# A change to a kernel

A Trainium2 kernel in raw Bass. Each change is traced through the code before it is run; then its result is given, and at the end why.

## The inputs

From the reference program:

~~~python
kernel_name = 'mk_vit_tower_cls_d2_tok_img512_r4_6244b1'
~~~

The reference program's inputs, by name, type and shape:

~~~text
x: float32 [32, 3, 64, 64]
cls_tok: float32 [1, 1, 128]
L0_tok_W: float32 [128, 768]
L0_tok_b: float32 [128]
L0_attn_wq: complex64 [8, 16, 16]
L0_attn_wk: complex64 [8, 16, 16]
L0_attn_wv: complex64 [8, 16, 16]
L0_attn_w1: complex64 [128, 128]
L0_attn_w2: complex64 [128, 128]
L0_attn_gn_scale: float32 [128]
L0_attn_gn_bias: float32 [128]
L0_ffn_gate_w: float32 [8, 128]
L0_ffn_gate_b: float32 [8]
L0_ffn_sw1: float32 [2, 512, 128]
L0_ffn_sb1: float32 [2, 512]
L0_ffn_sw2: float32 [2, 128, 512]
L0_ffn_sb2: float32 [2, 128]
L0_ffn_rw1: float32 [8, 512, 128]
L0_ffn_rb1: float32 [8, 512]
L0_ffn_rw2: float32 [8, 128, 512]
L0_ffn_rb2: float32 [8, 128]
L1_attn_w_qkv: float32 [128, 1536]
L1_attn_b_qkv: float32 [1536]
L1_attn_th1: float32 [8, 8]
L1_attn_th2: float32 [8, 8]
L1_attn_w_out: float32 [512, 128]
L1_attn_b_out: float32 [128]
L1_ffn_Wg: float32 [128, 32]
L1_ffn_W1: float32 [32, 128, 128]
L1_ffn_b1: float32 [32, 128]
L1_ffn_W2: float32 [32, 128, 128]
L1_ffn_b2: float32 [32, 128]
~~~

## The kernel

This version passes the check below. Parts that the changes do not touch are left out, as marked.

~~~python
from contextlib import ExitStack
import numpy as np
import concourse.bass as bass
from concourse import mybir
F32 = mybir.dt.float32
I32 = mybir.dt.int32
U32 = mybir.dt.uint32
F32R = mybir.dt.float32r
BF16 = mybir.dt.bfloat16
ALU = mybir.AluOpType
ACT = mybir.ActivationFunctionType
AX = mybir.AxisListType
B, S, D = 32, 17, 128
T = B * S
IMGS = 7
GT = IMGS * S
G = -(-T // GT)
KC = 6
H, E16 = 8, 16
EA, FF, FC = 10, 512, 4
NS = 2
ER = EA - NS
WR = 2 * ER + NS
DH = 64
HALF = T // 2
HC = 4
EM = 32
CAP = int(np.ceil(1.25 * 2 * T / EM))
SLOTS = CAP + CAP % 2
CHUNK = 8
QS = EM // CHUNK
CW = CHUNK * SLOTS
PAIR = 2 * SLOTS
FAR = 64
TURN_BANK = (5, 5, 5, 0)
RSQRT_SEED = 0x5F3759DF
V_BANKS = (4, 7, 3, 6)
EPS = 1e-5
def rows(g):
    return min(GT, T - g * GT)
def cols(g):
    return slice(g * GT, g * GT + rows(g))
def build(nc, dram, out):
    with ExitStack() as ctx:
        def sb(name, shape, dt=F32):
            return ctx.enter_context(nc.sbuf_tensor(name, shape, dt))
        def sb_in(scope, name, shape, dt=F32):
            return scope.enter_context(nc.sbuf_tensor(name, shape, dt))
        def sem(name):
            return ctx.enter_context(nc.semaphore(name))
        ps = ctx.enter_context(nc.psum_tensor("ps", [128, 8, 512], F32))
        ident = sb("ident", [128, 128])
# ... lines 53 to 73 left out
        before = sb("before", [GT, GT], BF16)
# ... lines 75 to 128 left out
        with ExitStack() as retention:
# ... lines 130 to 134 left out
            gn_scale = sb_in(retention, "gn_scale", [GT, D])
            gn_bias = sb_in(retention, "gn_bias", [GT, D])
            decay = sb_in(retention, "decay", [GT, 4, 2, GT])
            kT = sb_in(retention, "kT", [128, 2, T])
            qab = sb_in(retention, "qab", [128, 4, T])
            vg = sb_in(retention, "vg", [GT, G, 3 * D])
            sd = sb_in(retention, "sd", [GT, 2, 4, 2, 2, GT])
            y = sb_in(retention, "y", [GT, G, D])
            yc = sb_in(retention, "yc", [GT, G, D])
            gate = sb_in(retention, "gate", [GT, G, D])
            gate_s = sb_in(retention, "gate_s", [GT, G, D])
            gate_o = sb_in(retention, "gate_o", [GT, G, D])
            gn_sum = sb_in(retention, "gn_sum", [GT, G * H])
            gn_rstd = sb_in(retention, "gn_rstd", [GT, G * H])
            gn_tmp = sb_in(retention, "gn_tmp", [GT, G * H])
            zT = sb_in(retention, "zT", [128, T])
            sign = sb_in(retention, "sign", [128, 1])
            embed_ind = sb_in(retention, "embed_ind", [2, GT])
            embed_rows = sb_in(retention, "embed_rows", [2, D])
        with ExitStack() as hidden0:
            hid = sb_in(hidden0, "hid", [128, 2, FC, T])
            hid_hi = sb_in(hidden0, "hid_hi", [128, 2, FC, T], F32R)
            hid_lo = sb_in(hidden0, "hid_lo", [128, 2, FC, T], F32R)
            xT_hi = sb_in(hidden0, "xT_hi", [128, T], F32R)
            xT_lo = sb_in(hidden0, "xT_lo", [128, T], F32R)
# ... lines 160 to 189 left out
        rstd_ready = sem("rstd_ready")
        stats_ready = sem("stats_ready")
        aggr_ready = sem("aggr_ready")
        xn_turned = sem("xn_turned")
        xT_ready = sem("xT_ready")
        proj_done = sem("proj_done")
        proj_out = sem("proj_out")
        vg_done = sem("vg_done")
        vg_out = sem("vg_out")
        s_done = sem("s_done")
        s_out = sem("s_out")
        y_done = sem("y_done")
        y_out = sem("y_out")
        gexp_ready = sem("gexp_ready")
        gexp1_ready = sem("gexp1_ready")
        grecip_ready = sem("grecip_ready")
        pool_step = sem("pool_step")
        gates_ready = sem("gates_ready")
        z_ready = sem("z_ready")
        z_turned = sem("z_turned")
        zT_ready = sem("zT_ready")
        ret_done = sem("ret_done")
        logits_done = sem("logits_done")
        shifted = sem("shifted")
        exp_ready = sem("exp_ready")
# ... lines 215 to 281 left out
        def here(eng, *names):
            for n in names:
                eng.wait_ge(loaded[n], 16)
        def halves(ap):
            return ap.rearrange("p (a n) -> p a n", a=2)
        @blk.sync
        def _(sp):
            def load(name, dst, src):
                sp.dma_start(dst, src).then_inc(loaded[name], 16)
            load("patch_w", patch_w[:], dram["patch_w"])
            for c in range(KC):
# ... lines 293 to 339 left out
        def _(pool):
            def load(name, dst, src):
                pool.dma_start(dst, src).then_inc(loaded[name], 16)
            nc.gpsimd.memset(h[:, G - 1, :], 0.0)
            nc.gpsimd.memset(vg[:, G - 1, :], 0.0)
# ... lines 345 to 350 left out
            nc.gpsimd.memset(minus_half[:], -0.5)
            nc.gpsimd.memset(w_rows[:].bitcast(F32), 1.0).then_inc(zeroed, 1)
            load("embed_rows", embed_rows[:], dram["embed_rows"])
            load("embed_ind", embed_ind[:], dram["embed_ind"])
# ... lines 355 to 357 left out
            def rstd(nth):
                for g in range(G):
                    pool.wait_ge(var_ready, nth * G + g + 1)
                    nc.gpsimd.tensor_tensor(ln_rstd[:, g:g + 1], ln_var[:, g:g + 1], minus_half[:],
                                            ALU.pow).then_inc(rstd_ready, 1)
            pool.wait_ge(zeroed, 1)
            rstd(0)
            load("pair_sel", pair_sel[:], dram["pair_sel"])
            load("before", before[:], dram["before"])
            load("ones", ones[:], dram["ones"])
            pool.wait_ge(gexp_ready, 1)
            nc.gpsimd.tensor_scalar(gate[:], gate[:], 1.0, None, ALU.add).then_inc(gexp1_ready, 1)
            pool.wait_ge(grecip_ready, 1)
            nc.gpsimd.tensor_tensor(gate[:], gate[:], vg[:, :, 2 * D:3 * D], ALU.mult).then_inc(pool_step, 1)
            pool.wait_ge(pool_step, 1)
            here(pool, "gn_scale", "gn_bias")
            nc.gpsimd.tensor_tensor(gate_s[:], gate[:], gn_scale[:].unsqueeze(1).to_broadcast([GT, G, D]),
                                    ALU.mult).then_inc(gates_ready, 1)
            nc.gpsimd.tensor_tensor(gate_o[:], gate[:], gn_bias[:].unsqueeze(1).to_broadcast([GT, G, D]),
                                    ALU.mult).then_inc(gates_ready, 1)
            def split_w1(e, slot, w_use, reuse):
                pool.wait_ge(w1_loaded[slot], w_use)
                if reuse:
                    pool.wait_ge(up_done, e * FC - FC)
                nc.gpsimd.tensor_tensor(w1_hi[slot][:], w1_slot[slot][:], one[:].to_broadcast([128, FF]),
                                        ALU.mult).then_inc(w1_hi_ready, 1)
                pool.wait_ge(w1_hi_ready, e + 1)
                nc.gpsimd.tensor_tensor(w1_lo[slot][:], w1_slot[slot][:], w1_hi[slot][:].bitcast(F32),
                                        ALU.subtract).then_inc(w1_split, 1)
            def split_w2(e, slot, w_use, spent):
                pool.wait_ge(w2_loaded[slot], w_use)
                if spent is not None:
                    pool.wait_ge(down_done, spent)
                nc.gpsimd.tensor_tensor(w2_hi[slot][:], w2_slot[slot][:],
                                        one[:].unsqueeze(2).to_broadcast([128, FC, D]), ALU.mult).then_inc(w2_hi_ready, 1)
                pool.wait_ge(w2_hi_ready, e + 1)
                nc.gpsimd.tensor_tensor(w2_lo[slot][:], w2_slot[slot][:], w2_hi[slot][:].bitcast(F32),
                                        ALU.subtract).then_inc(w2_split, 1)
            for e in range(2):
                split_w1(e, e, 16, False)
                split_w2(e, e, 16, None)
            here(pool, "own_sel")
            nc.gpsimd.tensor_copy(pick_row[:], own_sel[:].unsqueeze(2).to_broadcast([WR, ER, 128])
                                  ).then_inc(pick_ready, 1)
            here(pool, "th1", "th2", "sel_m")
            nc.gpsimd.tensor_tensor(mix_w[:].rearrange("p h g m -> p (h g) m"),
                                    th1[:].unsqueeze(2).to_broadcast([GT, H * H, S]),
                                    sel_m[:].unsqueeze(1).to_broadcast([GT, H * H, S]),
                                    ALU.mult).then_inc(mixw_ready, 1)
            nc.gpsimd.tensor_tensor(mix2_w[:].rearrange("p c h m -> p (c h) m"),
                                    th2[:].rearrange("p c h -> p (c h)").unsqueeze(2).to_broadcast([HC * S, 2 * H, S]),
                                    sel_m[0:HC * S].unsqueeze(1).to_broadcast([HC * S, 2 * H, S]),
                                    ALU.mult).then_inc(mixw_ready, 1)
            rstd(1)
            for p in range(2):
                pool.wait_ge(hid_hi_ready, p + 1)
                nc.gpsimd.tensor_tensor(hid_lo[:, 0, 2 * p:2 * p + 2, :], hid[:, 0, 2 * p:2 * p + 2, :],
                                        hid_hi[:, 0, 2 * p:2 * p + 2, :].bitcast(F32),
                                        ALU.subtract).then_inc(hid_lo0_ready, 1)
            split_w1(2, 0, 32, True)
            split_w1(3, 1, 32, True)
            split_w2(2, 0, 32, 2)
            with pool.Fori(0, (EA - 4) // 2) as k:
                split_w1(k * 2 + 4, 0, k * 16 + 48, True)
                split_w2(k * 2 + 3, 1, k * 16 + 32, k * 4 + 6)
                split_w1(k * 2 + 5, 1, k * 16 + 48, True)
# ... lines 424 to 426 left out
            rstd(3)
            pool.wait_ge(xn_ready, 4 * G)
            nc.gpsimd.memset(buf[:, :, CW:], 0.0)
            nc.gpsimd.memset(mhid[:], 0.0).then_inc(gaps_zero, 1)
            pool.wait_ge(x_split, 1)
            nc.gpsimd.tensor_tensor(x_lo[:], xn[:], x_hi[:].bitcast(F32), ALU.subtract).then_inc(x_split, 1)
        @blk.scalar
        def _(act):
            def turn_out(layer):
                for g in range(G):
                    act.wait_ge(xn_turned, layer * G + g + 1)
                    nc.scalar.copy(xT[:, cols(g)], ps[:, TURN_BANK[layer] + g % 3, 0:rows(g)]).then_inc(xT_ready, 1)
            turn_out(0)
            here(act, "sign")
            for u in range(6):
# ... lines 442 to 444 left out
                if kind == 0:
                    nc.scalar.copy(halves(kT[:, j, :]), src).then_inc(proj_out, 1)
                elif kind == 1:
                    nc.scalar.activation(halves(qab[:, 2 * j, :]), src, ACT.Copy,
                                         scale=sign[:, 0:1]).then_inc(proj_out, 1)
                else:
                    nc.scalar.mul(halves(qab[:, 2 * j + 1, :]), src, -1.0).then_inc(proj_out, 1)
            act.wait_ge(zeroed, 1)
            for g in range(G):
                act.wait_ge(vg_done, g + 1)
                nc.scalar.copy(vg[0:rows(g), g, :], ps[0:rows(g), 4 + g % 4, 0:3 * D]).then_inc(vg_out, 1)
            act.wait_ge(vg_out, G)
            nc.scalar.activation(gate[:], vg[:, :, 2 * D:3 * D], ACT.Exp, scale=-1.0).then_inc(gexp_ready, 1)
            for g in range(G):
                act.wait_ge(y_done, g + 1)
                own = ps[0:rows(g), 4 + 2 * (g % 2):6 + 2 * (g % 2), :].rearrange("p b c -> p (b c)")
                for hh in range(H):
                    last = nc.scalar.copy(y[0:rows(g), g, hh * E16:(hh + 1) * E16],
                                          own[:, hh * (D + E16):hh * (D + E16) + E16])
                last.then_inc(y_out, 1)
            for g in range(G):
                act.wait_ge(z_turned, g + 1)
                nc.scalar.copy(zT[:, cols(g)], ps[:, 5 + g % 2, 0:rows(g)]).then_inc(zT_ready, 1)
            turn_out(1)
            act.wait_ge(shifted, 1)
            nc.scalar.activation(probs[:, :, 0:ER], probs[:, :, 0:ER], ACT.Exp).then_inc(exp_ready, 1)
            def gelus(e, parity, split=None, spent=None):
                for c in range(FC):
                    act.wait_ge(up_done, e * FC + (c + 1))
                    if split is not None and c % 2 == 0:
                        act.wait_ge(split[0], split[1] + c // 2)
                    nc.scalar.activation(halves(hid[:, parity, c]), ps[:, 2 * (c % 2):2 * (c % 2) + 2, 0:HALF],
# ... lines 477 to 485 left out
            for g in range(G):
                act.wait_ge(w_turned, g + 1)
                nc.scalar.copy(w_rowsT[:, cols(g)], ps[0:WR, 4 + g % 4, 0:rows(g)]).then_inc(wT_ready, 1)
            gelus(1, 1)
            gelus(2, 0, (hid_lo0_ready, 1), 2)
# ... lines 491 to 526 left out
            turn_out(3)
            nc.scalar.copy(x_hi[:], xn[:]).then_inc(x_split, 1)
            act.wait_ge(shifted, 2)
            nc.scalar.activation(probs[:], probs[:], ACT.Exp).then_inc(exp_ready, 1)
            for g in range(G):
                act.wait_ge(w_turned, G + g + 1)
                nc.scalar.copy(slotT[:, cols(g)], ps[0:EM, 3 + g % 4, 0:rows(g)]).then_inc(wT_ready, 1)
            def gathered(q):
                act.wait_ge(gather_done, q + 1)
                nc.scalar.copy(buf[:, q % 2, 0:CW], ps[:, 0, 0:CW]).then_inc(buf_ready, 1)
            gathered(0)
            for g in range(G):
                act.wait_ge(w_turned, 2 * G + g + 1)
                nc.scalar.copy(weightT[0:EM, cols(g)], ps[0:EM, 3 + g % 4, 0:rows(g)]).then_inc(wT_ready, 1)
            here(act, "moe_b1")
            for q in range(QS):
# ... lines 543 to 553 left out
                act.wait_ge(mdown_done, q + 1)
                nc.scalar.copy(o_hi[:, q], ps[0:PAIR, 3, :]).then_inc(mout_hi, 1)
            act.wait_ge(combined, QS)
            nc.scalar.copy(halves(yT[:]), ps[:, 6:8, 0:HALF]).then_inc(yT_ready, 1)
        @blk.vector
        def _(dve):
            steps = [0]
            def step(ins):
                steps[0] += 1
                ins.then_inc(dve_step, 1)
                dve.wait_ge(dve_step, steps[0])
            def rsqrt(out_, var, tmp):
                step(nc.vector.tensor_scalar(out_.bitcast(I32), var.bitcast(I32), -0.5, float(RSQRT_SEED),
                                             ALU.mult, ALU.add))
                for _ in range(3):
                    step(nc.vector.tensor_tensor(tmp, out_, out_, ALU.mult))
                    step(nc.vector.scalar_tensor_tensor(tmp, tmp, -0.5, var, ALU.mult, ALU.mult))
                    step(nc.vector.scalar_tensor_tensor(out_, tmp, 1.5, out_, ALU.add, ALU.mult))
            def stats(nth, g):
                dve.wait_ge(h_joined, nth * G + g + 1)
                nc.vector.bn_stats(bn[:, g, :], h[:, g, :]).then_inc(stats_ready, 1)
            def aggregate(nth, g):
                dve.wait_ge(stats_ready, nth * G + g + 1)
                nc.vector.bn_aggr(mv[:, g, :], bn[:, g, :]).then_inc(aggr_ready, 1)
            def variance(nth, g):
                dve.wait_ge(aggr_ready, nth * G + g + 1)
                nc.vector.tensor_scalar(ln_var[:, g:g + 1], mv[:, g, 1:2], EPS, None,
                                        ALU.add).then_inc(var_ready, 1)
            def normalise(nth, g):
                dve.wait_ge(rstd_ready, nth * G + g + 1)
                nc.vector.tensor_scalar(xn[:, g, :], h[:, g, :], mv[:, g, 0:1], ln_rstd[:, g:g + 1],
                                        ALU.subtract, ALU.mult).then_inc(xn_ready, 1)
            def layernorm(nth, join):
                for t in range(G + 4):
                    if t < G:
                        join(t).then_inc(h_joined, 1)
                    for late, piece in ((1, stats), (2, aggregate), (3, variance), (4, normalise)):
                        if 0 <= t - late < G:
                            piece(nth, t - late)
            def top2(n_experts, nth):
# ... lines 594 to 596 left out
                nc.vector.tensor_tensor(p, p, r_max[:].unsqueeze(2).to_broadcast(shape),
                                        ALU.subtract).then_inc(shifted, 1)
                dve.wait_ge(exp_ready, nth)
                step(nc.vector.tensor_reduce(r_sum[:], p, AX.X, ALU.add))
# ... lines 601 to 615 left out
                                              second[:, :, 0:n_experts], ALU.add)
                if nth == 2:
                    ins.then_inc(picked_ready, 1)
                    dve.wait_ge(picked_ready, 1)
                else:
                    step(ins)
            dve.wait_ge(zeroed, 1)
            def embedded(g):
                dve.wait_ge(embed_done, g + 1)
                return nc.vector.tensor_copy(h[0:rows(g), g, :], ps[0:rows(g), g, 0:D])
            layernorm(0, embedded)
            here(dve, "decay")
            for g in range(G):
                n = rows(g)
                if g >= 2:
                    dve.wait_ge(y_done, g - 1)
                for r in range(4):
                    u = 4 * g + r
                    dve.wait_ge(s_done, u + 1)
                    src = ps[0:n, u % 4, 0:4 * GT].rearrange("p (j a n) -> p j a n", j=2, a=2)[:, :, :, 0:n]
                    nc.vector.tensor_tensor(sd[0:n, g % 2, r, :, :, 0:n], src,
                                            decay[0:n, r, :, 0:n].unsqueeze(2).to_broadcast([n, 2, 2, n]),
                                            ALU.mult).then_inc(s_out, 1)
                if g == 1:
                    dve.wait_ge(gexp1_ready, 1)
                    nc.vector.reciprocal(gate[:], gate[:]).then_inc(grecip_ready, 1)
            per_head = [GT, G * H, E16]
            y_h = y[:].rearrange("p g (h e) -> p (g h) e", h=H)
            yc_h = yc[:].rearrange("p g (h e) -> p (g h) e", h=H)
            dve.wait_ge(y_out, G)
            step(nc.vector.tensor_reduce(gn_sum[:], y_h, AX.X, ALU.add))
            step(nc.vector.tensor_scalar(gn_sum[:], gn_sum[:], 1.0 / E16, None, ALU.mult))
            step(nc.vector.tensor_tensor(yc_h, y_h, gn_sum[:].unsqueeze(2).to_broadcast(per_head), ALU.subtract))
            step(nc.vector.tensor_tensor(y[:], yc[:], yc[:], ALU.mult))
            step(nc.vector.tensor_reduce(gn_sum[:], y_h, AX.X, ALU.add))
            step(nc.vector.tensor_scalar(gn_sum[:], gn_sum[:], 1.0 / E16, EPS, ALU.mult, ALU.add))
            rsqrt(gn_rstd[:], gn_sum[:], gn_tmp[:])
            step(nc.vector.tensor_tensor(yc_h, yc_h, gn_rstd[:].unsqueeze(2).to_broadcast(per_head), ALU.mult))
            dve.wait_ge(gates_ready, 2)
            step(nc.vector.tensor_tensor(yc[:], yc[:], gate_s[:], ALU.mult))
            nc.vector.tensor_tensor(yc[:], yc[:], gate_o[:], ALU.add).then_inc(z_ready, 1)
            def retained(g):
                n = rows(g)
                dve.wait_ge(ret_done, g + 1)
                return nc.vector.tensor_tensor(h[0:n, g, :], ps[0:n, g, 0:D], h[0:n, g, :], ALU.add)
            layernorm(1, retained)
            for g in range(G):
                dve.wait_ge(xT_ready, G + g + 1)
                step(nc.vector.tensor_copy(xT_hi[:, cols(g)], xT[:, cols(g)]))
                nc.vector.tensor_tensor(xT_lo[:, cols(g)], xT[:, cols(g)], xT_hi[:, cols(g)].bitcast(F32),
                                        ALU.subtract).then_inc(xT_split, 1)
            n = rows(G - 1)
            here(dve, "gate_b", "iota")
# ... lines 669 to 677 left out
            nc.vector.tensor_tensor(w_rows[:, :, ER:2 * ER], weight[:, :, 0:ER],
                                    w_rows[:, :, 0:ER].bitcast(F32), ALU.subtract).then_inc(weight_ready, 1)
            def low(e, parity, p):
                dve.wait_ge(hid_hi_ready, e * 2 + (p + 1))
                nc.vector.tensor_tensor(hid_lo[:, parity, 2 * p:2 * p + 2, :], hid[:, parity, 2 * p:2 * p + 2, :],
                                        hid_hi[:, parity, 2 * p:2 * p + 2, :].bitcast(F32),
                                        ALU.subtract).then_inc(hid_lo_ready, 1)
            def spread_weights(first, last_):
                for x in range(first, last_):
                    dve.wait_ge(w_all_done, x + 1)
                    nc.vector.tensor_copy(halves(w_all[:, x, :]), ps[:, 6:8, 0:HALF]).then_inc(w_all_out, 1)
            def combine0(e, parity):
                for a in range(2):
                    half = slice(a * HALF, (a + 1) * HALF)
                    dve.wait_ge(down_done, e * 2 + (3 + a))
                    nc.vector.tensor_tensor(scaled[:, half], ps[:, 6 - 2 * parity + a, 0:HALF],
                                            w_all[:, bass.ds(e - NS, 1), half].rearrange("p a n -> p (a n)"),
                                            ALU.mult).then_inc(scaled_ready, 1)
                    dve.wait_ge(scaled_ready, e * 2 + (a - 3))
                    nc.vector.tensor_tensor(acc[:, half], acc[:, half], scaled[:, half],
                                            ALU.add).then_inc(down_used, 1)
            spread_weights(0, 2)
            low(1, 1, 0)
# ... lines 701 to 724 left out
            def experts_joined(g):
                n = rows(g)
                dve.wait_ge(acc_turned, g + 1)
                return nc.vector.tensor_tensor(h[0:n, g, :], ps[0:n, g, 0:D], h[0:n, g, :],
                                               ALU.add)
# ... lines 730 to 733 left out
            def values_out(g):
                n = rows(g)
                dve.wait_ge(v_done, g + 1)
                nc.vector.tensor_tensor(v1[0:n, g, :], ps[0:n, V_BANKS[g % 4], :], b_v[0:n, :],
                                        ALU.add).then_inc(v_out, 1)
            def mask_dots(g):
                n = rows(g)
                if g >= 2:
                    dve.wait_ge(mix_done, g - 1)
                for p in range(2):
                    dve.wait_ge(dots_done, 2 * g + p + 1)
                    src = ps[0:n, p, 0:4 * GT].rearrange("p (c n) -> p c n", c=4)[:, :, 0:n]
                    nc.vector.tensor_tensor(dots_m[0:n, g % 2, p, :, 0:n], src,
                                            block_scaled[0:n, 0:n].unsqueeze(1).to_broadcast([n, 4, n]),
                                            ALU.mult).then_inc(dots_out, 1)
# ... lines 749 to 753 left out
            for i in range(G + 3):
# ... lines 755 to 757 left out
                if i < G:
# ... lines 759 to 762 left out
                    nc.vector.tensor_tensor(sm_e[0:n, i % 2], mixed,
                                            sm_max[0:n, i % 2].unsqueeze(2).to_broadcast([n, H, S]),
                                            ALU.subtract).then_inc(mix_read, 1)
                if i < G:
                    dve.wait_ge(sme_ready, i + 1)
# ... lines 768 to 829 left out
            def onehots(q, g):
                if q >= QS:
                    return
                m = rows(g)
                if q >= 2:
                    dve.wait_ge(wrow_done, q - 1)
                nc.vector.tensor_tensor(
                    disp[0:m, q % 2, g].rearrange("p (e c) -> p e c", e=CHUNK),
                    slots[0:m, g, q * CHUNK:(q + 1) * CHUNK].unsqueeze(2).to_broadcast([m, CHUNK, SLOTS]),
                    slot_row[0:m].unsqueeze(1).to_broadcast([m, CHUNK, SLOTS]),
                    ALU.is_equal).then_inc(onehot_ready, 1)
# ... lines 841 to 846 left out
            nc.vector.tensor_tensor(w_hl[:, :, CHUNK:2 * CHUNK], w_q, w_hl[:, :, 0:CHUNK].bitcast(F32),
                                    ALU.subtract).then_inc(w_split, 1)
            def slot_weights(q):
                dve.wait_ge(wrow_done, q + 1)
                if q >= 2:
                    dve.wait_ge(wcast_done, q - 1)
                nc.vector.tensor_tensor(
                    wrow[:, q % 2].rearrange("p (e c) -> p e c", e=CHUNK),
                    ps[0:2 * CHUNK, 2, 0:CW].rearrange("p (e c) -> p e c", e=CHUNK),
                    own_row[:].unsqueeze(2).to_broadcast([2 * CHUNK, CHUNK, SLOTS]),
                    ALU.mult).then_inc(wrow_ready, 1)
            def backs(q, units):
                for u in range(8 * q + units[0], 8 * q + units[1]):
                    dve.wait_ge(spread_done, u + 1)
                    if q >= 2:
                        dve.wait_ge(combined, q - 1)
                    nc.vector.tensor_scalar(halves(back[:, (u // 2) % 8, :])[:, u % 2],
                                            ps[0:PAIR, 4 + u % 2, 0:HALF],
                                            slot_col[:, 0:1], None, ALU.is_equal).then_inc(back_ready, 1)
            def low_out(q):
                dve.wait_ge(mout_hi, q + 1)
                nc.vector.tensor_tensor(o_lo[:, q], ps[0:PAIR, 3, :], o_hi[:, q].bitcast(F32),
                                        ALU.subtract).then_inc(mout_lo, 1)
            dve.wait_ge(gaps_zero, 1)
            onehots(1, 0)
# ... lines 872 to 910 left out
            for g in range(G):
                n = rows(g)
                dve.wait_ge(y_turned, g + 1)
                nc.vector.scalar_tensor_tensor(ymoe[0:n, g, :], ps[0:n, g, 0:D], kept[0:n, g:g + 1],
                                               h[0:n, g, :], ALU.mult, ALU.add).then_inc(result_ready, 1)
        @blk.tensor
        def _(pe):
            def mm(out_, lhsT, rhs, first=True, last=True):
                return nc.tensor.matmul(out_, lhsT, rhs, start=first, stop=last)
            def turn(ready, base, src, turned, evacuated, after=False, bank=5, banks=2, groups=range(G), between=None):
                for g in groups:
                    n = rows(g)
                    pe.wait_ge(ready, base[g])
                    if g >= banks or after:
                        pe.wait_ge(evacuated[0], evacuated[1] + max(g + 1 - banks, 0))
                    nc.tensor.transpose(ps[0:src.shape[2], bank + g % banks, 0:n], src[0:n, g, :],
                                        ident[0:n, 0:n]).then_inc(turned, 1)
                    if between is not None and g >= 1:
                        between(g - 1)
            def turn_tokens(layer, groups=range(G), between=None):
                turn(xn_ready, [layer * G + g + 1 for g in range(G)], xn, xn_turned, (xT_ready, layer * G),
                     bank=TURN_BANK[layer], banks=3, groups=groups, between=between)
# ... lines 933 to 939 left out
            for g in range(G):
                n = rows(g)
                mm(ps[0:n, g, 0:D], patchesT[:, KC - 1, cols(g)], patch_w[:, KC - 1, :], False, False)
                mm(ps[0:n, g, 0:D], embed_ind[:, 0:n], embed_rows[:], False, True).then_inc(embed_done, 1)
            here(pe, "ident")
            turn_tokens(0)
# ... lines 946 to 957 left out
            def scores(g):
                n = rows(g)
                for r in range(4):
                    u = 4 * g + r
                    if u >= 4:
                        pe.wait_ge(s_out, u - 3)
                    dst = ps[0:n, u % 4, 0:4 * GT].rearrange("p (j a n) -> p j a n", j=2, a=2)
                    for j in range(2):
                        last = mm(dst[:, j, :, 0:n], kT[32 * r:32 * r + 32, j, cols(g)],
                                  qab[32 * r:32 * r + 32, 2 * j:2 * j + 2, cols(g)])
                    last.then_inc(s_done, 1)
            def retain(g):
                n = rows(g)
                pe.wait_ge(s_out, 4 * g + 4)
                if g >= 2:
                    pe.wait_ge(y_out, g - 1)
                for hh in range(H):
                    r, j = hh % 4, hh // 4
                    dst = ps[0:n, 4 + 2 * (g % 2) + j, r * D:(r + 1) * D]
                    mm(dst, sd[0:n, g % 2, r, j, 0, 0:n], vg[0:n, g, 0:D], True, False)
                    last = mm(dst, sd[0:n, g % 2, r, j, 1, 0:n], vg[0:n, g, D:2 * D], False, True)
                last.then_inc(y_done, 1)
            pe.wait_ge(proj_out, 6)
            scores(0)
            pe.wait_ge(vg_out, G)
            for g in range(1, G):
                scores(g)
                retain(g - 1)
            retain(G - 1)
            turn(z_ready, [1] * G, yc, z_turned, (zT_ready, 0))
            here(pe, "w_ret_out")
            for g in range(G):
                n = rows(g)
                pe.wait_ge(zT_ready, g + 1)
                mm(ps[0:n, g, 0:D], zT[:, cols(g)], w_ret_out[:]).then_inc(ret_done, 1)
            def logits(layer, g, bank, w):
                n_e = w.shape[1]
                pe.wait_ge(xT_ready, layer * G + g + 1)
                mm(ps[0:rows(g), bank, g * n_e:(g + 1) * n_e], xT[:, cols(g)], w[:]).then_inc(logits_done, 1)
            here(pe, "gate_w")
            turn_tokens(1, between=lambda g: logits(1, g, 4, gate_w))
            logits(1, G - 1, 4, gate_w)
            def up(e, slot, peeled_first=False, after_chunk=None):
                pe.wait_ge(w1_split, e + 1)
                for c in range(FC):
# ... lines 1003 to 1010 left out
                    if after_chunk is not None:
                        after_chunk(c)
            def down(e, slot, pair, used=None, first=True, final=True, first_expert=False, after_half=None):
                pe.wait_ge(w2_split, e + 1)
                for a in range(2):
# ... lines 1016 to 1030 left out
            def all_weights(x):
                if x >= 1:
                    pe.wait_ge(w_all_out, x)
                for a in range(2):
                    last = mm(ps[:, 6 + a, 0:HALF], pick_row[:, x, :], w_rowsT[:, a * HALF:(a + 1) * HALF])
                last.then_inc(w_all_done, 1)
# ... lines 1037 to 1046 left out
            for a in range(2):
                mm(ps[:, 4 + a, 0:HALF], b2_rows[:], w_rowsT[:, a * HALF:(a + 1) * HALF].bitcast(F32),
                   False, True).then_inc(down_done, 1)
            up(3, 1)
            pe.wait_ge(w_all_out, ER)
# ... lines 1052 to 1058 left out
            for g in range(G):
                pe.wait_ge(down_used, 2 * (EA - 1) - (1 if (g + 1) * GT <= HALF else 0))
                nc.tensor.transpose(ps[0:rows(g), g, 0:D], acc[:, cols(g)],
                                    ident[:]).then_inc(acc_turned, 1)
            turn_tokens(2)
            here(pe, "w_qkv", "w_out")
# ... lines 1065 to 1072 left out
            def values(g):
                if g >= len(V_BANKS):
                    pe.wait_ge(v_out, g - len(V_BANKS) + 1)
                mm(ps[0:rows(g), V_BANKS[g % 4], :], xT[:, cols(g)], w_qkv[:, 2 * H * DH:]).then_inc(v_done, 1)
            pe.wait_ge(qk_out, 8)
            pe.wait_ge(mixw_ready, 2)
            def dots(g):
                n = rows(g)
                if g >= 1:
                    pe.wait_ge(dots_out, 2 * g)
                for c in range(4):
                    for p in range(2):
                        last = mm(ps[0:n, p, c * GT:c * GT + n], k1T[64 * p:64 * p + 64, c, cols(g)],
                                  qT[64 * p:64 * p + 64, c, cols(g)])
                        if c == 3:
                            last.then_inc(dots_done, 1)
            def mix(g):
                n = rows(g)
                pe.wait_ge(dots_out, 2 * g + 2)
                if g >= 1:
                    pe.wait_ge(mix_read, g)
                for hh in range(H):
                    last = mm(ps[0:n, 2, 0:H * S], dots_m[0:n, g % 2, hh % 2, hh // 2, 0:n],
                              mix_w[0:n, hh].rearrange("p g m -> p (g m)"), hh == 0, hh == H - 1)
                last.then_inc(mix_done, 1)
            def turn_probs(g):
                n = rows(g)
                pe.wait_ge(smp_ready, g + 1)
                if g >= 1:
                    pe.wait_ge(attn_ready, 2 * g)
                flat = sm_p[0:n, g % 2].rearrange("p h m -> p (h m)")
                for c in range(2):
                    last = nc.tensor.transpose(ps[0:HC * S, 5, c * 128:c * 128 + n],
                                               flat[:, c * HC * S:(c + 1) * HC * S], ident[0:n, 0:n])
                last.then_inc(p_turned, 1)
            def mix2(g):
                n = rows(g)
                pe.wait_ge(pT_ready, g + 1)
                for c in range(2):
                    last = mm(ps[0:n, 5, 0:H * S], pT[:, g % 2, c, 0:n],
                              mix2_w[:, c].rearrange("p h m -> p (h m)"), c == 0, c == 1)
                last.then_inc(mix2_done, 1)
            def turn_attn(g):
                n = rows(g)
                for p in range(2):
                    pe.wait_ge(attn_ready, 2 * g + p + 1)
                    if g >= 1:
                        pe.wait_ge(attnT_ready, 2 * g + p - 1)
                    elif p == 0:
                        pe.wait_ge(v_out, G)
                    for i in range(4):
                        last = nc.tensor.transpose(ps[0:n, 4 + 3 * p, i * GT:i * GT + n],
                                                   attn[0:n, g % 2, 4 * p + i, 0:n], ident[0:n, 0:n])
                    last.then_inc(attn_turned, 1)
            def attend(g):
                n = rows(g)
                pe.wait_ge(attnT_ready, 2 * g + 2)
                if g >= 1:
                    pe.wait_ge(ao_ready, g)
                for hh in range(H):
                    last = mm(ps[64 * (hh % 2):64 * (hh % 2) + 64, 3, (hh // 2) * GT:(hh // 2) * GT + n],
                              v1[0:n, g, hh * DH:(hh + 1) * DH], attnT[0:n, g % 2, hh // 4, hh % 4, 0:n])
                last.then_inc(pv_done, 1)
            def project(g):
                n = rows(g)
                pe.wait_ge(ao_ready, g + 1)
                if g >= 1:
                    pe.wait_ge(h_joined, 3 * G + g)
                for c in range(4):
                    last = mm(ps[0:n, 6, 0:D], aoT[:, g % 2, c, 0:n], w_out[:, c, :], c == 0, c == 3)
                last.then_inc(proj1_done, 1)
# ... lines 1144 to 1197 left out
            def weight_rows(q):
                if q >= 1:
                    pe.wait_ge(mhid_ready, q)
                for g in range(G):
                    n = rows(g)
                    last = mm(ps[0:2 * CHUNK, 2, 0:CW], w_hl[0:n, g * QS + q, :], disp[0:n, q % 2, g, :],
                              g == 0, g == G - 1)
                last.then_inc(wrow_done, 1)
            def moe_up(q, part):
                if part == 0:
                    pe.wait_ge(buf_ready, q + 1)
                    pe.wait_ge(gaps_zero, 1)
                    if q >= 1:
                        pe.wait_ge(relu_ready, 2 * q)
                for e in range(4 * part, 4 * part + 4):
                    last = mm(ps[:, 1, e * SLOTS:(e + 3) * SLOTS], m1[:, q * CHUNK + e, :],
                              buf[:, q % 2, e * SLOTS:(e + 3) * SLOTS])
                if part == 1:
                    last.then_inc(mup_done, 1)
            def weight_cast(q):
                pe.wait_ge(wrow_ready, q + 1)
                mm(ps[:, 2, 0:CW], ones_r[:], wrow[:, q % 2, :]).then_inc(wcast_done, 1)
            def moe_down(q, part):
                if part == 0:
                    pe.wait_ge(mhid_ready, q + 1)
                    if q >= 1:
                        pe.wait_ge(mout_lo, q)
                for p in (2 * part, 2 * part + 1):
                    for half in range(2):
                        last = mm(ps[0:PAIR, 3, p * D:(p + 1) * D],
                                  mhid[:, q, p, half * SLOTS:half * SLOTS + PAIR],
                                  m2[:, q * CHUNK + 2 * p + half, :], half == 0, half == 1)
                if part == 1:
                    last.then_inc(mdown_done, 1)
            def spread(u):
                if u >= 2:
                    pe.wait_ge(back_ready, u - 1)
                mm(ps[0:PAIR, 4 + u % 2, 0:HALF], pair_sel[:, u // 2, :],
                   slotT[:, (u % 2) * HALF:(u % 2 + 1) * HALF]).then_inc(spread_done, 1)
            def combine(q, part):
                if part == 0:
                    pe.wait_ge(mout_lo, q + 1)
                    pe.wait_ge(back_ready, 8 * q + 8)
                for p in (2 * part, 2 * part + 1):
                    for o in (o_hi, o_lo):
                        for a in range(2):
                            last = mm(ps[:, 6 + a, 0:HALF], o[:, q, p * D:(p + 1) * D],
                                      back[:, (4 * q + p) % 8, a * HALF:(a + 1) * HALF], False,
                                      q == QS - 1 and p == 3 and o is o_lo)
                if part == 1:
                    last.then_inc(combined, 1)
# ... lines 1249 to 1288 left out
def lay_out(i):
# ... lines 1290 to 1300 left out
    def parts(w):
        return w.view(f).reshape(*w.shape, 2)
# ... lines 1303 to 1305 left out
    for hh in range(H):
# ... lines 1307 to 1319 left out
    at = np.arange(GT)
# ... lines 1321 to 1349 left out
    a["slot_col"] = np.tile(c, 2)[:, None]
    a["pair_sel"] = (np.arange(EM)[:, None, None] == 2 * np.arange(EM // 2)[:, None] +
                     np.arange(PAIR) // SLOTS).astype(f)
    a["own_row"] = np.tile(np.eye(CHUNK, dtype=f), (2, 1))
# ... lines 1354 to 1358 left out
def kernel(**inputs):
    import concourse.bacc as bacc
    from concourse.bass_utils import run_bass_kernel_spmd
    arrays = lay_out({k: np.ascontiguousarray(v) for k, v in inputs.items()})
    nc = bacc.Bacc("TRN2", target_bir_lowering=False, num_devices=1)
    dram = {k: nc.dram_tensor("in_" + k, v.shape, mybir.dt.from_np(v.dtype), kind="ExternalInput").ap()
            for k, v in arrays.items()}
    out = nc.dram_tensor("out_h", (T, D), F32, kind="ExternalOutput").ap()
    build(nc, dram, out)
    r = run_bass_kernel_spmd(nc, [{"in_" + k: v for k, v in arrays.items()}], core_ids=[0])
    return r.results[0]["out_h"].reshape(B, S, D)
~~~

## The check

Each version is built for the chip and then run in the instruction-level simulator with its race detector on. The run must end, and the outputs must be finite and agree with the reference within bounds. A version can fail by a data race, a semaphore race, a deadlock, NaN or inf, wrong values, a read of memory that it has not written, or a refusal by the build. The simulator fills memory that was never written with NaN and refuses most reads of bytes that still belong to an earlier tile.

## Change 1, to the kernel above

~~~diff
--- before.py
+++ after.py
@@ -144,7 +144,10 @@
             gate = sb_in(retention, "gate", [GT, G, D])
             gate_s = sb_in(retention, "gate_s", [GT, G, D])
             gate_o = sb_in(retention, "gate_o", [GT, G, D])
-            gn_sum = sb_in(retention, "gn_sum", [GT, G * H])
+            yT_raw = sb_in(retention, "yT_raw", [128, 2, 2, GT])
+            gn_bn = sb_in(retention, "gn_bn", [GT, G * H, 6])
+            gn_mv = sb_in(retention, "gn_mv", [GT, G * H, 2])
+            gn_var = sb_in(retention, "gn_var", [GT, G * H])
             gn_rstd = sb_in(retention, "gn_rstd", [GT, G * H])
             gn_tmp = sb_in(retention, "gn_tmp", [GT, G * H])
             zT = sb_in(retention, "zT", [128, T])
@@ -199,6 +202,12 @@
         s_done = sem("s_done")
         s_out = sem("s_out")
         y_done = sem("y_done")
+        yT_out = sem("yT_out")
+        yh_turned = sem("yh_turned")
+        gn_mean_ready = sem("gn_mean_ready")
+        centred = sem("centred")
+        gn_step = sem("gn_step")
+        gated = sem("gated")
         y_out = sem("y_out")
         gexp_ready = sem("gexp_ready")
         gexp1_ready = sem("gexp1_ready")
@@ -367,7 +376,7 @@
             load("ones", ones[:], dram["ones"])
             pool.wait_ge(gexp_ready, 1)
             nc.gpsimd.tensor_scalar(gate[:], gate[:], 1.0, None, ALU.add).then_inc(gexp1_ready, 1)
-            pool.wait_ge(grecip_ready, 1)
+            pool.wait_ge(grecip_ready, G)
             nc.gpsimd.tensor_tensor(gate[:], gate[:], vg[:, :, 2 * D:3 * D], ALU.mult).then_inc(pool_step, 1)
             pool.wait_ge(pool_step, 1)
             here(pool, "gn_scale", "gn_bias")
@@ -408,6 +417,11 @@
                                     th2[:].rearrange("p c h -> p (c h)").unsqueeze(2).to_broadcast([HC * S, 2 * H, S]),
                                     sel_m[0:HC * S].unsqueeze(1).to_broadcast([HC * S, 2 * H, S]),
                                     ALU.mult).then_inc(mixw_ready, 1)
+            pool.wait_ge(gn_mean_ready, 1)
+            nc.gpsimd.tensor_tensor(yc[:].rearrange("p g (h e) -> p (g h) e", h=H),
+                                    y[:].rearrange("p g (h e) -> p (g h) e", h=H),
+                                    gn_mv[:, :, 0:1].to_broadcast([GT, G * H, E16]),
+                                    ALU.subtract).then_inc(centred, 1)
             rstd(1)
             for p in range(2):
                 pool.wait_ge(hid_hi_ready, p + 1)
@@ -455,13 +469,19 @@
                 nc.scalar.copy(vg[0:rows(g), g, :], ps[0:rows(g), 4 + g % 4, 0:3 * D]).then_inc(vg_out, 1)
             act.wait_ge(vg_out, G)
             nc.scalar.activation(gate[:], vg[:, :, 2 * D:3 * D], ACT.Exp, scale=-1.0).then_inc(gexp_ready, 1)
-            for g in range(G):
-                act.wait_ge(y_done, g + 1)
-                own = ps[0:rows(g), 4 + 2 * (g % 2):6 + 2 * (g % 2), :].rearrange("p b c -> p (b c)")
-                for hh in range(H):
-                    last = nc.scalar.copy(y[0:rows(g), g, hh * E16:(hh + 1) * E16],
-                                          own[:, hh * (D + E16):hh * (D + E16) + E16])
-                last.then_inc(y_out, 1)
+            for g in range(G + 1):
+                if g < G:
+                    act.wait_ge(y_done, g + 1)
+                    nc.scalar.copy(yT_raw[:, g % 2, :, 0:rows(g)],
+                                   ps[:, 4 + g % 2, 0:2 * GT].rearrange("p (j n) -> p j n", j=2)[:, :, 0:rows(g)]
+                                   ).then_inc(yT_out, 1)
+                if g >= 1:
+                    f, n = g - 1, rows(g - 1)
+                    act.wait_ge(yh_turned, f + 1)
+                    nc.scalar.copy(
+                        y[0:n, f, :].rearrange("p (j r e) -> p j r e", j=2, r=4),
+                        ps[0:n, 6 + f % 2, 0:256].rearrange("p (j r e) -> p j r e", j=2, r=4)[:, :, :, 0:E16]
+                    ).then_inc(y_out, 1)
             for g in range(G):
                 act.wait_ge(z_turned, g + 1)
                 nc.scalar.copy(zT[:, cols(g)], ps[:, 5 + g % 2, 0:rows(g)]).then_inc(zT_ready, 1)
@@ -625,6 +645,10 @@
                 return nc.vector.tensor_copy(h[0:rows(g), g, :], ps[0:rows(g), g, 0:D])
             layernorm(0, embedded)
             here(dve, "decay")
+            def head_stats(g):
+                dve.wait_ge(y_out, g + 1)
+                for hh in range(H):
+                    nc.vector.bn_stats(gn_bn[:, g * H + hh, :], y[:, g, hh * E16:(hh + 1) * E16]).then_inc(gn_step, 1)
             for g in range(G):
                 n = rows(g)
                 if g >= 2:
@@ -636,24 +660,37 @@
                     nc.vector.tensor_tensor(sd[0:n, g % 2, r, :, :, 0:n], src,
                                             decay[0:n, r, :, 0:n].unsqueeze(2).to_broadcast([n, 2, 2, n]),
                                             ALU.mult).then_inc(s_out, 1)
-                if g == 1:
+                for f in ((), (0,), (1, 2), (3, 4), ())[g]:
                     dve.wait_ge(gexp1_ready, 1)
-                    nc.vector.reciprocal(gate[:], gate[:]).then_inc(grecip_ready, 1)
-            per_head = [GT, G * H, E16]
-            y_h = y[:].rearrange("p g (h e) -> p (g h) e", h=H)
-            yc_h = yc[:].rearrange("p g (h e) -> p (g h) e", h=H)
-            dve.wait_ge(y_out, G)
-            step(nc.vector.tensor_reduce(gn_sum[:], y_h, AX.X, ALU.add))
-            step(nc.vector.tensor_scalar(gn_sum[:], gn_sum[:], 1.0 / E16, None, ALU.mult))
-            step(nc.vector.tensor_tensor(yc_h, y_h, gn_sum[:].unsqueeze(2).to_broadcast(per_head), ALU.subtract))
-            step(nc.vector.tensor_tensor(y[:], yc[:], yc[:], ALU.mult))
-            step(nc.vector.tensor_reduce(gn_sum[:], y_h, AX.X, ALU.add))
-            step(nc.vector.tensor_scalar(gn_sum[:], gn_sum[:], 1.0 / E16, EPS, ALU.mult, ALU.add))
-            rsqrt(gn_rstd[:], gn_sum[:], gn_tmp[:])
-            step(nc.vector.tensor_tensor(yc_h, yc_h, gn_rstd[:].unsqueeze(2).to_broadcast(per_head), ALU.mult))
+                    nc.vector.reciprocal(gate[:, f, :], gate[:, f, :]).then_inc(grecip_ready, 1)
+                if g >= 3:
+                    head_stats(g - 3)
+            def head_means(g):
+                dve.wait_ge(gn_step, H * (g + 1))
+                for hh in range(g * H, g * H + H):
+                    last = nc.vector.bn_aggr(gn_mv[:, hh, :], gn_bn[:, hh, :])
+                return last
+            for g in range(G - 3, G):
+                head_means(g - 2)
+                head_stats(g)
+            head_means(G - 2)
+            last = head_means(G - 1)
+            last.then_inc(gn_mean_ready, 1)
+            dve.wait_ge(gn_mean_ready, 1)
+            step(nc.vector.tensor_scalar(gn_var[:], gn_mv[:, :, 1], EPS, None, ALU.add))
+            rsqrt(gn_rstd[:], gn_var[:], gn_tmp[:])
             dve.wait_ge(gates_ready, 2)
-            step(nc.vector.tensor_tensor(yc[:], yc[:], gate_s[:], ALU.mult))
-            nc.vector.tensor_tensor(yc[:], yc[:], gate_o[:], ALU.add).then_inc(z_ready, 1)
+            step(nc.vector.tensor_tensor(gate_s[:].rearrange("p g (h e) -> p (g h) e", h=H),
+                                         gate_s[:].rearrange("p g (h e) -> p (g h) e", h=H),
+                                         gn_rstd[:].unsqueeze(2).to_broadcast([GT, G * H, E16]), ALU.mult))
+            dve.wait_ge(centred, 1)
+            for g in range(G + 1):
+                if g < G:
+                    nc.vector.tensor_tensor(yc[:, g, :], yc[:, g, :], gate_s[:, g, :], ALU.mult).then_inc(gated, 1)
+                if g >= 1:
+                    dve.wait_ge(gated, g)
+                    nc.vector.tensor_tensor(yc[:, g - 1, :], yc[:, g - 1, :], gate_o[:, g - 1, :],
+                                            ALU.add).then_inc(z_ready, 1)
             def retained(g):
                 n = rows(g)
                 dve.wait_ge(ret_done, g + 1)
@@ -970,21 +1007,35 @@
                 n = rows(g)
                 pe.wait_ge(s_out, 4 * g + 4)
                 if g >= 2:
+                    pe.wait_ge(yT_out, g - 1)
+                for j in range(2):
+                    for a in range(2):
+                        for r in range(4):
+                            at = a * D + (4 * j + r) * E16
+                            last = mm(ps[32 * r:32 * r + 32, 4 + g % 2, j * GT:j * GT + n],
+                                      vg[0:n, g, at:at + 32], sd[0:n, g % 2, r, j, a, 0:n], a == 0, a == 1)
+                last.then_inc(y_done, 1)
+            def turn_heads(g):
+                n = rows(g)
+                pe.wait_ge(yT_out, g + 1)
+                if g >= 2:
                     pe.wait_ge(y_out, g - 1)
-                for hh in range(H):
-                    r, j = hh % 4, hh // 4
-                    dst = ps[0:n, 4 + 2 * (g % 2) + j, r * D:(r + 1) * D]
-                    mm(dst, sd[0:n, g % 2, r, j, 0, 0:n], vg[0:n, g, 0:D], True, False)
-                    last = mm(dst, sd[0:n, g % 2, r, j, 1, 0:n], vg[0:n, g, D:2 * D], False, True)
-                last.then_inc(y_done, 1)
+                for j in range(2):
+                    last = nc.tensor.transpose(ps[0:n, 6 + g % 2, j * D:(j + 1) * D], yT_raw[:, g % 2, j, 0:n],
+                                               ident[:])
+                last.then_inc(yh_turned, 1)
             pe.wait_ge(proj_out, 6)
             scores(0)
             pe.wait_ge(vg_out, G)
             for g in range(1, G):
                 scores(g)
                 retain(g - 1)
+                if g >= 2:
+                    turn_heads(g - 2)
             retain(G - 1)
-            turn(z_ready, [1] * G, yc, z_turned, (zT_ready, 0))
+            turn_heads(G - 2)
+            turn_heads(G - 1)
+            turn(z_ready, [g + 1 for g in range(G)], yc, z_turned, (zT_ready, 0))
             here(pe, "w_ret_out")
             for g in range(G):
                 n = rows(g)
~~~

### Trace

1. The diff by hunk.
 - Buffers: `gn_sum` goes. `yT_raw` [128,2,2,119], `gn_bn` [119,40,6], `gn_mv` [119,40,2] and `gn_var` [119,40] come.
 - Semaphores: `yT_out`, `yh_turned`, `gn_mean_ready`, `centred`, `gn_step` and `gated` are new.
 - Pool: it waits `grecip_ready` for G, and a subtraction into `yc` precedes `rstd(1)`.
 - ACT: one copy to `yT_raw` from bank 4+g%2, then one copy to `y` from bank 6+g%2.
 - DVE: `head_stats`, per-group reciprocals, `head_means`, variance, `gate_s` scaling, and grouped gating with `z_ready` five times.
 - PE: `retain` writes transposed heads, `turn_heads` turns them back, and `turn` waits `g + 1`.

2. Sizes. T=544 and GT=119 give G=5 and rows 119,119,119,119,68. The tuple `((), (0,), (1, 2), (3, 4), ())` has five entries, one per g, and names each group once. `grecip_ready` reaches 5, which equals Pool's wait.

3. `retain` values. The old form computed sd.T @ vg for each head and kept columns hh*16..+16. The new form has lhsT `vg[0:n, g, at:at+32]` and rhs `sd[0:n, g%2, r, j, a, 0:n]`, giving [32, n] with rows 0..15 equal to head 4j+r transposed. Does `at+32` run out of range? For j=1, r=3, a=1, at=240 and the end is 272, below 384. The extra 16 rows mix other vg columns, which are finite and written. Head order 4j+r matches the old `hh % 4, hh // 4`.

4. Accumulation bits. All outputs of one g share one bank, so can one start flag spoil another group? For j=0, the a=0 starts go to quadrants r=0..3, and then a=1 adds. Only then does j=1 start. The Trainium skill's PSUM page limits the clear to bank × written quadrants and makes different quadrants independent. In each quadrant the j=0 group is finished before j=1 clears bits, and data stays. Output start partitions 0/32/64/96 with M=32 are column tiles that the TensorE page accepts; the row tile starts at 0 in every case, so no two row tiles meet.

5. `turn_heads` and the copy to `y`. The input is `yT_raw[:, g%2, j, 0:n]`, 128 partitions by n; the output is [n,128] at column j*128. Column j*128+32r+e holds head 4j+r, element e. ACT views 0:256 as (2,4,32) and keeps 0:16, writing (2,4,16) in `y`. The layout agrees. All four quadrants of `yT_raw` columns 0:n are filled, so the identity product meets no unwritten value; for g=4 only columns 0:68 are both written and read.

6. Reuse of PSUM. Banks 4 and 5: `retain(2)` waits `yT_out` 1, `retain(3)` 2 and `retain(4)` 3, each the evacuation of the same bank. The first use follows `pe.wait_ge(vg_out, G)`. Banks 6 and 7: `turn_heads(2)` waits `y_out` 1, and `turn_heads(4)` waits 3. Both hold.

7. Reuse of `yT_raw`. ACT writes slot 0 at g=2 with no wait visible in that branch. Has `turn_heads(0)` been read out? The tail of ACT's trip g=1 waits `yh_turned` 1, which is `turn_heads(0)`. At g=4 the trip g=3 tail waited 3, which is `turn_heads(2)`. The slot is free each time.

8. Cycle check.
 - PE order: scores 1, retain 0; scores 2, retain 1, turn 0; scores 3, retain 2, turn 1; scores 4, retain 3, turn 2; retain 4, turn 3, turn 4.
 - DVE at g=3 finishes `s_out` 16, then waits `y_out` 1. That needs turn 0 and ACT trip 1 (`y_done` 2), both before any need of `s_out` above 12.
 - DVE at g=4 finishes `s_out` 20, then waits `y_out` 2: turn 1 and ACT trip 2 (`y_done` 3). `retain(4)` has its 20.
 - ACT trip 4 needs `y_done` 5 and `yh_turned` 4; `turn_heads(3)` needs `yT_out` 4 and `y_out` 2. The last trip needs `yh_turned` 5. No cycle among these.

9. DVE statistics. `gn_step` rises 8 per group, all from DVE. After the loop the count is 16; `head_means(0)` waits 8, stats 2, means 1 waits 16, stats 3, means 2 waits 24, stats 4, means 3 waits 32, means 4 waits 40. Each aggregate follows its own stats. Only the last `bn_aggr` increments `gn_mean_ready`; does that cover the other 39 for Pool? The TensorE page calls DVE strict FIFO, and the PSUM page says an engine-attached update fires on completion, so the earlier ones are behind it. DVE also waits that semaphore before reading `gn_mv[:, :, 1]`. The variance takes the same slot as the layernorm's `mv[:, g, 1:2]`, plus EPS.

10. Rows 68..118 of `y[:, 4, :]`. `bn_stats` reads all 119 partitions, and ACT writes only 68. The old `tensor_reduce` read the same bytes of the same `y`, so their first writer lies in the left-out Pool lines before `zeroed`, on which both ACT and DVE wait. The set of bytes read is unchanged.

11. Pool subtraction. Before, DVE made `yc`; now Pool does, with `y` and `gn_mv` ordered by `gn_mean_ready`. The broadcast [119,40,1] to [119,40,16] is in SBUF and legal. DVE waits `centred` 1, and the DVE part up to `gn_mean_ready` waits on nothing Pool does later than `gexp1_ready`. Pool's intermediate splits use `reuse` False and `spent` None, so they wait only on loads. Whether an SP load waits on something after `z_ready` is in left-out lines.

12. Gating. `gate_s` is scaled in place after `gates_ready` 2 through `step`. The result yc*(gate_s*rstd)+gate_o equals the old form. At trip g the add for g-1 waits `gated` g, which is its own multiply. `z_ready` reaches g+1 after group g, matching `turn`. Banks 5 and 6 are empty then, because `z_ready` follows `y_out` 5 and all evacuation. No visible line still waits on `z_ready` for an older meaning.

13. Space and aliasing. Growth is 1904+960+320 = 3184 bytes in a scoped region; the total cannot be formed. `hid`, `xT_hi` and the like take the region over after `xT_ready` of layer 1, which follows every new access through `z_ready` and `ret_done`.

14. Weighing. The riskiest new access is ACT's rewrite of `yT_raw[:, g % 2]`, closed by `act.wait_ge(yh_turned, f + 1)` in the preceding trip. Next is DVE's dependence on Pool through `centred`, where only unseen loads could matter. No fault stands in the printed lines; a pass is forecast.

Verdict before the run: it passes the check (chance of passing: 83 in 100).

### Result

The version passed the check.

## Why change 1 passed

A near version failed with a data race:

~~~text
RaceCondition: Single-core race (core 0)
READ(gn_bn) without proper synchronization with prior op WRITE(gn_bn) which is DVE instruction #67, but this READ is only synchronized with DVE instructions through #66.
Prior Instruction I-866 : DVE BNStats wait:S[y_out]>=3 out=[dt.float32@gn_bn_set+96:[[240, 119], [1, 6]]] in=[dt.float32@y_set+256:[[640, 119], [1, 16]]]  update:S[gn_step]++1
Current Instruction I-925 : DVE BNStatsAggregate wait:S[gn_step]>=16 out=[dt.float32@gn_mv_set+32:[[80, 119], [1, 2]]] in=[dt.float32@gn_bn_set+96:[[240, 119], [1, 6]]] 
~~~

From that version to this one:

~~~diff
--- before.py
+++ after.py
@@ -666,12 +666,14 @@
                 if g >= 3:
                     head_stats(g - 3)
+            def head_means(g):
+                dve.wait_ge(gn_step, H * (g + 1))
+                for hh in range(g * H, g * H + H):
+                    last = nc.vector.bn_aggr(gn_mv[:, hh, :], gn_bn[:, hh, :])
+                return last
             for g in range(G - 3, G):
+                head_means(g - 2)
                 head_stats(g)
-                for hh in range(H * (g - (G - 3)), H * (g - (G - 3)) + H):
-                    dve.wait_ge(gn_step, H * (G - 3))
-                    nc.vector.bn_aggr(gn_mv[:, hh, :], gn_bn[:, hh, :])
-            dve.wait_ge(gn_step, H * G)
-            for hh in range(3 * H, G * H):
-                last = nc.vector.bn_aggr(gn_mv[:, hh, :], gn_bn[:, hh, :])
+            head_means(G - 2)
+            last = head_means(G - 1)
             last.then_inc(gn_mean_ready, 1)
             dve.wait_ge(gn_mean_ready, 1)
~~~

The place most easily broken is the Vector engine's read-after-write on `gn_bn`: `bn_stats` writes it and `bn_aggr` reads it on one queue. The checker does not accept queue order as completion. The message says this, and the VectorE page likewise says the pipeline flush makes no same-engine read-after-write safe.

`dve.wait_ge(gn_step, H * (g + 1))` keeps it right. Each group adds 8 increments, so the waits are 8, 16, 24, 32 and 40, and each covers exactly the group then aggregated.

The near version waited for `H * (G - 3)`, which is 16, in all three trips. That covers groups 0 and 1. Its trip g=4 aggregates heads 16 to 23, group 2, which needs 24.

The message names that pair. I-866 writes `gn_bn_set+96` (16 × 6) from `y_set+256` (2 × 128) after `y_out` 3. I-925 reads the same bytes under `gn_step` >= 16. The order is known through #66, and the write is #67.

On a chip the near version is not run. Other Vector instructions stand between the pair, and the VectorE page measured one as enough for its cases, so harm there is unlikely.

The trace in hindsight. The forecast was right. Step 9 decided it: it pairs `head_means` waits 8, 16, 24, 32 and 40 with 8 increments per group, and the recount agrees.

Step 7 is false in "no wait visible in that branch": the branch holds `act.wait_ge(y_done, g + 1)`, 3 at g=2, and `retain(2)` is issued after `turn_heads(0)`. Its conclusion stands. Step 11 is likewise inexact in "they wait only on loads": the splits also wait on `w1_hi_ready` and `w2_hi_ready`, but Pool's own preceding multiplies raise these, so no cycle arises from them.

Steps 10 and 11 rested on left-out lines: who fills rows 68 to 118 of `y[:, 4, :]`, and what the loads wait for. The pass settles both for the simulator. Step 14 ranked `yT_raw` riskiest, while the near version failed at `gn_bn`.

To carry over. When Vector statistics are pipelined by group under one counting semaphore, compute for each aggregation the count that its own group's last write reaches, and check that the wait grows with the group rather than staying constant.
